# A change to a kernel

A Trainium2 kernel in Tile for eight cores. Each change is traced through the code before it is run; then its result is given, and at the end why.

## The inputs

From the reference program:

~~~python
kernel_name = 'mk_macaron_d1_jaxref_r2_a0cfcf'
_drawn_inputs = setup_float32
def setup_float32(seed: int=0):
    np.random.seed(seed)
    _w = jnp.asarray
    def _L0_attn_setup():
        import jax, jax.numpy as jnp
        import numpy as np
        import math
        B, T, E = (1, 1024, 512)
        H = 16
        D = E // H
        L = 64
        key = jax.random.key(0)
        ks = jax.random.split(key, 7)
        s = lambda fan: 1.0 / math.sqrt(fan)
        return {'hidden_states': jax.random.normal(ks[0], (B, T, E), dtype=jnp.float32), 'Wq': jax.random.normal(ks[1], (E, E), dtype=jnp.float32) * s(E), 'Wk_down': jax.random.normal(ks[2], (L, E), dtype=jnp.float32) * s(E), 'Wv_down': jax.random.normal(ks[3], (L, E), dtype=jnp.float32) * s(E), 'q_to_latent': jax.random.normal(ks[4], (H, D, L), dtype=jnp.float32) * s(D), 'v_up': jax.random.normal(ks[5], (H, L, D), dtype=jnp.float32) * s(L), 'Wout': jax.random.normal(ks[6], (E, E), dtype=jnp.float32) * s(E)}
    _L0_attn_in = _L0_attn_setup()
    def _L0_ffn_setup():
        import jax, jax.numpy as jnp
        import numpy as np
        CAPACITY_RATIO = 0.75
        key = jax.random.key(0)
        k1, k2, k3 = jax.random.split(key, 3)
        B, L, D = (4, 4096, 512)
        x = jax.random.normal(k1, (B, L, D), dtype=jnp.float32)
        w_router = jax.random.normal(k2, (D,), dtype=jnp.float32) * 0.02
        w_block = jax.random.normal(k3, (D, D), dtype=jnp.float32) * 0.02
        return {'x': x, 'w_router': w_router, 'w_block': w_block}
    _L0_ffn_in = _L0_ffn_setup()
    _d = {'L0_attn_hidden_states': _L0_attn_in['hidden_states'], 'L0_attn_Wq': _L0_attn_in['Wq'], 'L0_attn_Wk_down': _L0_attn_in['Wk_down'], 'L0_attn_Wv_down': _L0_attn_in['Wv_down'], 'L0_attn_q_to_latent': _L0_attn_in['q_to_latent'], 'L0_attn_v_up': _L0_attn_in['v_up'], 'L0_attn_Wout': _L0_attn_in['Wout'], 'L0_ffn_w_router': _L0_ffn_in['w_router'], 'L0_ffn_w_block': _L0_ffn_in['w_block']}
    _x0 = _d['L0_attn_hidden_states']
    _d['L0_attn_hidden_states'] = jax.random.normal(jax.random.fold_in(jax.random.key(0), 1), (8, 1024, 512), dtype=_x0.dtype)
    del _x0
    return _d
def setup_float32(seed=0):
    import zlib
    import numpy as np
    out = dict(_drawn_inputs(seed))
    spreads = {}
    factors = {}
    for name, (base, spread) in spreads.items():
        noise = np.random.default_rng([zlib.crc32(name.encode()), seed]).standard_normal(out[name].shape)
        drawn = base * np.exp(spread * noise) if base else spread * noise
        out[name] = jnp.asarray(drawn.astype(out[name].dtype))
    for name, factor in factors.items():
        out[name] = (out[name] * factor).astype(out[name].dtype)
    return out
def setup_inputs():
    return {k: jnp.asarray(v).astype(jnp.bfloat16) for k, v in setup_float32(0).items()}
~~~

## The kernel

This version passes the check below. Parts that the changes do not touch are left out, as marked.

~~~python
from concourse import bass, mybir
from concourse.libnrt import PhysicalAddress, get_dma_mask_from_physical, logical_to_physical_core_id
F = mybir.dt.float32
B = mybir.dt.bfloat16
AF = mybir.ActivationFunctionType
ALU = mybir.AluOpType
AX = mybir.AxisListType
PSUM = bass.MemoryType.PSUM
ET = mybir.EngineType
T, E, H, D, L = 1024, 512, 16, 32, 64
NT, KT_, NCH, CW = 8, 4, 4, 256
KSEL = 768
WARM0, WARM1 = 2.7, 4200
EPS = 1e-5
def input_shard_spec():
    return {"L0_attn_hidden_states": (("core_a", "core_b", "hbm"), None, None)}
QD = 5
GPOOL = set()
GAP = 0.3
DPG = 0
H1P = -29
WCN = 1
WCP = -31
F1P = -20
DPK = 59
H2P = 642
H2DEP = ["avlast"]
POSTP = (100, 102, 54, 64)
TKP = (570, 575, 580)
PTP = 590
POSTS = 5
POSTF = (642, 645, 646, 700)
class Sched:
    LAT = {"PE": 0.2, "ACT": 0.17, "DVE": 0.15, "POOL": 0.15, "SP": 2.2}
    SLOTS = {"ms": 2, "cx": 1, "lg3": 1, "lg2": 1, "s": 5}
    SWITCH = 0.108
    HOLD = {"PE": 0.25, "ACT": 0.6, "DVE": 0.8, "POOL": 0.6, "SP": 0.3}
    def __init__(self):
        self.ops, self.ready_keys, self.by_key = [], {}, {}
    def ext(self, key, t):
        self.ready_keys[key] = t
    phase = 0
    last = "lg_62"
    def op(self, eng, cost, fn, r=(), w=(), alloc=None, free=None, prio=0.0, mode=0, cols=0, ph=None):
        ph = self.phase if ph is None else ph
        r = list(r) + (["X"] if ph else []) + (["Y"] if ph == 2 else [])
        o = dict(eng=eng, ph=ph, cost=cost, fn=fn, r=list(r), w=list(w), alloc=alloc, free=list(free or ()), prio=prio, mode=mode, id=len(self.ops), cols=cols)
        for k in o["w"]:
            self.by_key.setdefault(k, []).append(o["id"])
        self.ops.append(o)
        return o
    def run(self, dummy=None, warm=3900, between=None):
        ops = self.ops
        key_deps = []
        users = {}
        for o in ops:
            d = set()
            for k in o["r"]:
                if k in self.by_key:
                    d |= {i for i in self.by_key[k] if i != o["id"]}
                else:
                    assert k in self.ready_keys, k
            key_deps.append(d)
        nleft = [len(d) for d in key_deps]
        succ = [[] for _ in ops]
        for i, d in enumerate(key_deps):
            for j in d:
                succ[j].append(i)
        rt = [max([self.ready_keys.get(k, 0.0) for k in o["r"]] + [0.0]) for o in ops]
        freers = {}
        for o in ops:
            for f in o["free"]:
                freers.setdefault(f, []).append(o["id"])
        tag_of = {o["alloc"][1]: o["alloc"][0] for o in ops if o["alloc"]}
        slots = {t: [0.0] * n for t, n in self.SLOTS.items()}
        pend_free = {f: len(v) for f, v in freers.items()}
        free_t = {}
        eng_t = {"PE": 0.0, "ACT": 0.0, "DVE": 0.0, "POOL": 0.0, "SP": 0.0}
        pe_mode = 0
        cand = {e: set() for e in eng_t}
        for o in ops:
            if nleft[o["id"]] == 0:
                cand[o["eng"]].add(o["id"])
        order, done = [], 0
        hist = []
        eng_x = 0
        dstop = False
        while done < len(ops):
            best = None
            for e, t in eng_t.items():
                cs = []
                for i in cand[e]:
                    o = ops[i]
                    s = max(t, rt[i])
                    if o["alloc"]:
                        av = slots[o["alloc"][0]]
                        if not av:
                            continue
                        s = max(s, min(av))
                    cs.append((s, o["prio"], i))
                if not cs:
                    continue
                b = min(cs)
                while True:
                    lim = b[0] + (1.0 if b[1] < 0 else self.HOLD[e]) * ops[b[2]]["cost"]
                    up = [x for x in cs if x[1] < b[1] - 3 and x[0] < lim]
                    if not up:
                        break
                    b = min(up, key=lambda x: (x[1], x[0]))
                if best is None or b[:2] < best[:2]:
                    best = b
            assert best is not None, "scheduler stuck"
            s, _, i = best
            o = ops[i]
            e = o["eng"]
            if e == "PE" and dummy is not None and not dstop:
                t = eng_t["PE"]
                if s - t > GAP and t > dummy[2]:
                    recent = sum(c for (x, c) in hist if x > t - 3.41)
                    if recent < warm:
                        order.append((t, -1, None, eng_x))
                        eng_t["PE"] = t + dummy[0] + (self.SWITCH if pe_mode else 0)
                        pe_mode = 0
                        hist.append((t, dummy[1]))
                        continue
            cost = o["cost"]
            if e == "PE":
                if o["mode"] != pe_mode:
                    cost += self.SWITCH
                    pe_mode = o["mode"]
                hist.append((s, o["cols"]))
                if len(hist) > 200:
                    hist = hist[-100:]
            end = s + cost
            eng_t[e] = end
            order.append((s, i, o, o["ph"]))
            if "X" in o["w"] or "Y" in o["w"]:
                eng_x += 1
                if eng_x == 2:
                    for e2 in ("PE", "DVE"):
# ... lines 141 to 157 left out
        def emit(ph):
            for s, i, o, p in order:
                if p == ph:
                    (dummy[3] if o is None else o["fn"])()
# ... lines 162 to 166 left out
    def op(self, eng, cost, fn, **kw):
        fn()
def kernel(tc, ins, outs):
    nc = tc.nc
    V, S, G, PE, SP = nc.vector, nc.scalar, nc.gpsimd, nc.tensor, nc.sync
# ... lines 172 to 174 left out
    with tc.tile_pool(name="cst", bufs=1) as cst:
        wk_cm = tc.tile_pool(name="wk", bufs=2, reuse_waits="tile")
        wk = wk_cm.__enter__()
        psM_cm = tc.tile_pool(name="psM", bufs=1, space=PSUM, reuse_waits="tile")
        psM = psM_cm.__enter__()
        psS_cm = tc.tile_pool(name="psS", bufs=5, space=PSUM, reuse_waits="tile")
        ps = psS_cm.__enter__()
        su_cm = tc.tile_pool(name="su", bufs=1, reuse_waits="tile")
        su = su_cm.__enter__()
        x_sb = [su.tile([128, 2, E], B, name=f"x{i}") for i in range(4)]
        wcol = cst.tile([128, KT_, 2], B, name="wcol")
# ... lines 186 to 188 left out
        wb = wk.tile([128, KT_, E], B, name="wb", tag="x2", bufs=2)
        SP.dma_start(out=wb[:], in_=ins["L0_ffn_w_block"][:, :].rearrange("(k p) e -> p k e", p=128))
        q2l = su.tile([128, 4, L], B, name="q2l")
        SP.dma_start(out=q2l[:], in_=ins["L0_attn_q_to_latent"][:, :, :].rearrange("h d l -> (h d) l").rearrange("(a p) l -> p a l", p=128))
        wo_n = wk.tile([128, KT_, E], B, name="wo_n", tag="x2", bufs=2)
        wow = cst.tile([128, 4, 2], B, name="wow")
        xw = cst.tile([128, 2, 2], F, name="xw")
        nsw = cst.tile([128, 1], F, name="nsw")
        thr = [cst.tile([128, 2], F, name=f"thr{c}") for c in range(NCH - 1)]
        vup = cst.tile([128, H, D], B, name="vup")
        SP.dma_start(out=vup[64:128, :, :], in_=ins["L0_attn_v_up"][:, :, :].rearrange("h l d -> l h d"))
        wbc = cst.tile([128, E], B, name="wbc")
        SP.dma_start(out=wbc[:], in_=ins["L0_ffn_w_router"][:].unsqueeze(0).to_broadcast([128, E]))
        G.memset(wcol[:, :, 1], 1.0)
        mhalf = cst.tile([128, 8], F, name="mhalf")
        V.memset(mhalf[:], -0.5)
        ones = cst.tile([128, 128], B, name="ones")
        V.memset(ones[:], 1.0)
        ident = cst.tile([128, 128], B, name="ident")
        G.affine_select(out=ident[:], in_=ones[:], compare_op=ALU.is_equal, fill=0.0, base=0, pattern=[[-1, 128]], channel_multiplier=1)
        identf = cst.tile([128, 128], F, name="identf")
        G.tensor_copy(out=identf[:], in_=ident[:])
        tri = cst.tile([128, 128], B, name="tri")
        G.affine_select(out=tri[:], in_=ones[:], compare_op=ALU.is_gt, fill=0.0, base=0, pattern=[[1, 128]], channel_multiplier=-1)
        zeros = cst.tile([128, 240], B, name="zeros")
        V.memset(zeros[:], 0.0)
        onem = cst.tile([128, 128], B, name="onem")
        V.memset(onem[:], 1.0 / E)
        dum = cst.tile([128, 1], F, name="dum")
        S.activation(out=dum[:], in_=mhalf[:, 0:1], func=AF.Gelu_apprx_tanh)
        wc = cst.tile([128, KT_, E], B, name="wc")
        wqT = cst.tile([128, KT_, E], B, name="wqT")
        wlT = cst.tile([128, KT_, 128], B, name="wlT")
        q2lT = cst.tile([64, 512], B, name="q2lT")
        woT = cst.tile([128, 4, E], B, name="woT")
        x1 = [cst.tile([128, E], F, name=f"x1_{i}") for i in range(NT)]
# ... lines 225 to 229 left out
        s1 = cst.tile([128, NT], F, name="s1")
        s2 = cst.tile([128, NT], F, name="s2")
        srow2 = cst.tile([128, T], F, name="srow2")
        Gb = [cst.tile([128, NT, CW], B, name=f"Gb{c}") for c in range(NCH)]
        Kc = [cst.tile([128, 4, CW], B, name=f"K{c}") for c in range(NCH)]
        Qc = [cst.tile([128, 4, CW], B, name=f"Q{c}") for c in range(NCH)]
        Vt = [cst.tile([128, H, 33], B, name=f"V{i}") for i in range(NT)]
        for i in range(NT):
            G.memset(Vt[i][:, :, 32:33], 1.0)
        yu = [cst.tile([128, 2, E], B, name=f"yu{c}") for c in range(NCH)]
        dl = [cst.tile([128, 2, E], B, name=f"dl{c}") for c in range(NCH)]
        recs = cst.tile([128, NCH, 4, 2, 4], F, name="recs")
        ms_cm = tc.manual_schedule(engines={ET.PE, ET.Activation, ET.DVE, ET.Pool, ET.SP})
        ms_cm.__enter__()
        tiles = {}
        cxb = psM.tile([128, 512], F, name="cxb", tag="cx")
# ... lines 246 to 248 left out
        def mm(n, N):
            return n * max(N / 1950.0, 0.026)
        def dps(N):
            return 0.07 + 1.04e-3 * N
        def aps(N):
            return 0.06 + 0.835e-3 * N
        def evict(eng, out, in_):
            if eng == "ACT":
                S.copy(out=out, in_=in_)
            else:
                V.tensor_copy(out=out, in_=in_)
        def ecost(eng, N):
            return aps(N) if eng == "ACT" else dps(N)
        def pt(pool, shape, dt, key, tag, bufs=None):
            kw = {} if bufs is None else {"bufs": bufs}
            tiles[key] = pool.tile(shape, dt, name=key, tag=tag, **kw)
            return tiles[key]
        def ptt(shape, dt, key, tag):
# ... lines 267 to 269 left out
            full = psL().tile([128, n, 512], F, name=key, tag=tag)
# ... lines 271 to 273 left out
                w *= d
            ap = ap[:, 0:w]
            if len(shape) == 3:
                ap = ap.rearrange("p (a b) -> p a b", b=shape[2])
            tiles[key] = ap
            return ap
        def wt(shape, dt, key, tag=None, bufs=None, pool=None):
            if key not in tiles:
                kw = {} if bufs is None else {"bufs": bufs}
                if tag is not None:
                    kw["tag"] = tag
                tiles[key] = (pool or wk).tile(shape, dt, name=key, **kw)
            return tiles[key]
        def keep_warm():
            PE.matmul(cxb[:, 264:504], lhsT=zeros[:, 0:128], rhs=zeros[:], start=False, stop=True, skip_group_check=True)
        NBN = 8
        mv = cst.tile([128, NT, 2], F, name="mv1")
        ssq = cst.tile([128, NT], F, name="ssq")
        ve1 = cst.tile([128, NT], F, name="ve1")
        rstd1 = cst.tile([128, NT], F, name="rstd1")
        sumw = cst.tile([128, 1], F, name="sumw")
        tmp1 = cst.tile([128, NT], F, name="tmp1")
        cms = su.tile([128, E], B, name="cms")
        xT = [wk.tile([128, 2, KT_, 128], B, name=f"xT{i}", tag="cn" if i < 3 else "gl", bufs=3 if i < 3 else 4) for i in range(4)]
        srow = su.tile([128, T], F, name="srow")
        for i in range(4):
            sc.ext(f"x{i}", 3.5 + 0.77 * i)
        for k, t in (("wb", 7.3), ("wlT", 9.6), ("wqT", 11.4), ("woT", 13.2), ("q2l", 8.0), ("vup", 9.0), ("wcol", 4.5), ("wo_n", 16.0)):
            sc.ext(k, t)
        def f():
            wu = pt(ps, [128, 512], F, "wu", "s")
            for r in range(27):
                PE.matmul(wu[:, 0:128], lhsT=ones[:], rhs=ones[:], start=True, stop=True)
            dm = cxb[:, 264:504]
            PE.matmul(dm, lhsT=zeros[:, 0:128], rhs=zeros[:], start=True, stop=True)
        sc.op("PE", 2.6, f, alloc=("s", "wu"), free=["wu"], prio=-100)
        def scp_alloc():
            tiles["scp"] = cxb[:, 0:16].rearrange("p (a b) -> p a b", b=2)
        for i2 in range(4):
            def f(i2=i2):
                tp = pt(ps, [128, 2, KT_, 128], B, f"xtp{i2}", "s")
                for a in range(2):
                    for k in range(KT_):
                        PE.transpose(tp[:, a, k, :], x_sb[i2][:, a, k * 128:(k + 1) * 128], ident[:])
            sc.op("PE", 0.7, f, r=[f"x{i2}"], w=[f"xtp{i2}"], alloc=("s", f"xtp{i2}"), prio=-50 + i2)
            e = "ACT"
            def f(i2=i2, e=e):
                evict(e, xT[i2][:], tiles[f"xtp{i2}"][:])
            sc.op(e, ecost(e, 1024), f, r=[f"xtp{i2}"], w=[f"xT{i2}"], free=[f"xtp{i2}"], prio=-50 + i2)
            for a in range(2):
                i = i2 * 2 + a
                if i < NBN:
                    def f(i=i):
                        st = su.tile([128, 6], F, name=f"st1_{i}", tag="st", bufs=4)
                        V.bn_stats(out=st[:], in_=x_sb[i // 2][:, i % 2, :])
                        V.bn_aggr(out=mv[:, i, :], in_=st[:])
                    sc.op("DVE", 0.68, f, r=[f"x{i2}"], w=["mvA"], prio=-40 + i)
                else:
                    def f(i=i):
                        jk = su.tile([128, E], B, name=f"jk{i}", tag="jk", bufs=2)
                        S.activation(out=jk[:], in_=x_sb[i // 2][:, i % 2, :], func=AF.Square, accum_out=ssq[:, i:i + 1])
                    sc.op("ACT", 0.62, f, r=[f"x{i2}"], w=["ssq"], prio=-45 + i)
            def f(i2=i2):
                if i2 == 0:
                    scp_alloc()
                for a in range(2):
                    for k in range(KT_):
                        PE.matmul(tiles["scp"][:, i2 * 2 + a, :], lhsT=xT[i2][:, a, k, :], rhs=wcol[:, k, :], start=(k == 0), stop=(k == KT_ - 1))
            sc.op("PE", 0.3, f, r=[f"xT{i2}", "wcol"] + (["sc0"] if i2 else []), w=["scp"] + (["sc0"] if i2 == 0 else []), alloc=("cx", "scp") if i2 == 0 else None, prio=-60)
        def f():
            V.tensor_scalar(out=ve1[:, 0:NBN], in0=mv[:, 0:NBN, 1], scalar1=EPS, scalar2=None, op0=ALU.add)
        sc.op("DVE", 0.07, f, r=["mvA"], w=["ve1a"], prio=-30)
        def f():
            G.tensor_tensor(out=rstd1[:, 0:NBN], in0=ve1[:, 0:NBN], in1=mhalf[:, 0:NBN], op=ALU.pow)
        sc.op("POOL", 1.3, f, r=["ve1a"], w=["rstd1"], prio=-30)
        def f():
            swp = pt(psM, [128, 1], F, "swp", "ms", 2)
            for k in range(KT_):
                PE.matmul(swp[:], lhsT=wcol[:, k, 0:1].to_broadcast([128, 128]), rhs=ones[:, 0:1], start=(k == 0), stop=(k == KT_ - 1))
        sc.op("PE", 0.11, f, r=["wcol"], w=["swp"], alloc=("ms", "swp"), prio=-30)
        sc.op("DVE", 0.07, lambda: V.tensor_copy(out=sumw[:], in_=tiles["swp"][:]), r=["swp"], w=["sumw"], free=["swp"], prio=-30)
        def f():
            V.tensor_scalar(out=tmp1[:], in0=mv[:, :, 0], scalar1=sumw[:, 0:1], scalar2=None, op0=ALU.mult)
            V.tensor_tensor(out=tmp1[:], in0=tiles["scp"][:, :, 0], in1=tmp1[:], op=ALU.subtract)
        sc.op("DVE", 0.28, f, r=["mvA", "sumw", "scp"], w=["tmp1"], free=["scp"], prio=-30)
        sc.op("DVE", 0.1, lambda: V.tensor_tensor(out=s1[:], in0=tmp1[:], in1=rstd1[:], op=ALU.mult), r=["tmp1", "rstd1"], w=["s1"], prio=-30)
        for kk in range(4):
            def f(kk=kk):
                cm = pt(ps, [128, E], F, "cm", "s") if kk == 0 else tiles["cm"]
                PE.matmul(cm[:], lhsT=onem[:], rhs=wb[:, kk, :], start=(kk == 0), stop=(kk == KT_ - 1))
            sc.op("PE", 0.43, f, r=["wb"] + ([f"cm{kk - 1}"] if kk else []), w=[f"cm{kk}"], alloc=("s", "cm") if kk == 0 else None, prio=-25, cols=512)
        sc.op("ACT", 0.48, lambda: S.copy(out=cms[:], in_=tiles["cm"][:]), r=["cm3"], w=["cms"], free=["cm"], prio=-25)
        for k in range(KT_):
            e = "POOL" if k < WCN else "DVE"
            sc.op(e, 1.1 if k < WCN else 0.34, lambda k=k, e=e: (G if e == "POOL" else V).tensor_tensor(out=wc[:, k, :], in0=wb[:, k, :], in1=cms[:], op=ALU.subtract),
                  r=["cms"], w=["wc"], prio=WCP)
        def wtrans(key, dst, srcs, dep, prio, parts=128):
            def f():
                tq = pt(ps, [parts, E], B, "tw" + key, "s")
                for a in range(4):
                    PE.transpose(tq[:, a * 128:(a + 1) * 128], srcs[a], ident[:])
            sc.op("PE", 0.27, f, r=[dep], w=["tw" + key], alloc=("s", "tw" + key), prio=prio, cols=512)
            sc.op("ACT", 0.48, lambda: S.copy(out=dst, in_=tiles["tw" + key][:]), r=["tw" + key], w=[key], free=["tw" + key], prio=prio)
        wtrans("q2lT", q2lT[:], [q2l[:, a, :] for a in range(4)], "q2l", -10, 64)
        wqk = ["wqT"]
        wok = ["woT"]
        for h in range(4):
            def f(h=h):
                rp = pt(ps, [128, CW], F, f"rpa{h}", "s")
                for i in range(2):
                    ii = h * 2 + i
                    PE.matmul(rp[:, i * 128:(i + 1) * 128], lhsT=s1[:, ii:ii + 1].to_broadcast([128, 128]), rhs=identf[:], start=True, stop=True)
            sc.op("PE", 0.53, f, r=["s1"], w=[f"rpa{h}"], alloc=("s", f"rpa{h}"), prio=(-30, -22, -12, -12)[h], cols=1024)
            e = "DVE" if h == 0 else "ACT"
            sc.op(e, 0.33, lambda h=h, e=e: evict(e, srow[:, h * CW:(h + 1) * CW], tiles[f"rpa{h}"][:]), r=[f"rpa{h}"], w=[f"srow{h}"], free=[f"rpa{h}"], prio=(-30, -22, -12, -12)[h])
        for i in range(NT):
            p = -15 if i < 2 else H1P
            for kk in range(2):
                def f(i=i, kk=kk):
                    hp = pt(ps, [128, E], F, f"h1_{i}", "s") if kk == 0 else tiles[f"h1_{i}"]
                    for k in (2 * kk, 2 * kk + 1):
                        PE.matmul(hp[:], lhsT=xT[i // 2][:, i % 2, k, :], rhs=wc[:, k, :], start=(k == 0), stop=(k == KT_ - 1))
                sc.op("PE", 0.53, f, r=[f"xT{i // 2}", "wc"] + ([f"h1a{i}"] if kk else []), w=[f"h1{'ab'[kk]}{i}"], alloc=("s", f"h1_{i}") if kk == 0 else None, prio=p + 0.1 * i, cols=1024)
            def f(i=i):
                g = wt([128, E], B, f"g1_{i}", "g1", 8, su)
                S.activation(out=g[:], in_=tiles[f"h1_{i}"][:], func=AF.Gelu_apprx_tanh, scale=rstd1[:, i:i + 1])
            sc.op("ACT", 0.58, f, r=[f"h1b{i}", "rstd1"], w=[f"g1_{i}", "gelus"], free=[f"h1_{i}"], prio=p + 0.1 * i)
        def rank_ops(pref, s_col, srow_, c, pf, pool, prio, need, gcopies):
            o = c * CW
            g = lambda: wt([128, NT, CW], B, f"G{pref}{c}", "G", gcopies, pool)
            def fe():
                eq = wt([128, 2, 128], B, f"eq{pref}{c}", "eq", 4, pool)
                for a in range(2):
                    i = 2 * c + a
                    V.tensor_scalar(out=eq[:, a, :], in0=srow_[:, i * 128:(i + 1) * 128], scalar1=s_col[:, i:i + 1], scalar2=None, op0=ALU.is_equal)
            sc.op("DVE", 0.26, fe, r=need(c, [2 * c]), w=[f"eq0{pref}{c}"], prio=prio)
            def fm():
                eq = tiles[f"eq{pref}{c}"]
                G.affine_select(out=eq[:], in_=eq[:], compare_op=ALU.is_gt, fill=0.0, base=0, pattern=[[0, 2], [1, 128]], channel_multiplier=-1)
            sc.op("POOL", 0.36, fm, r=[f"eq0{pref}{c}"], w=[f"eq{pref}{c}"], prio=prio)
            for Jp in range(4):
                def f(Jp=Jp, eng=None):
                    gg = g()
                    for J in (2 * Jp, 2 * Jp + 1):
                        w = min(max((J + 1) * 128 - o, 0), CW)
                        if w > 0:
                            eng.tensor_scalar(out=gg[:, J, :w], in0=srow_[:, o:o + w], scalar1=s_col[:, J:J + 1], scalar2=None, op0=ALU.is_lt)
                        if w < CW:
                            eng.tensor_scalar(out=gg[:, J, w:], in0=srow_[:, o + w:o + CW], scalar1=s_col[:, J:J + 1], scalar2=None, op0=ALU.is_le)
                e = "POOL" if (c, Jp) in GPOOL else "DVE"
                sc.op(e, (0.42 if Jp != c else 0.5) if e == "DVE" else 0.9, lambda f=f, e=e: f(eng=V if e == "DVE" else G), r=need(c, [2 * Jp]) + (["Q0_1"] if c >= 2 and e == "DVE" else []), w=[f"G{pref}{c}_{Jp}"], prio=prio)
            def f():
                cnt = pt(psM, [128, 2], F, f"cnt{pref}{c}", "ms", 2)
                gg, eq = tiles[f"G{pref}{c}"], tiles[f"eq{pref}{c}"]
                for a in range(2):
                    for J in range(NT):
                        PE.matmul(cnt[:, a:a + 1], lhsT=gg[:, J, a * 128:(a + 1) * 128], rhs=ones[:, 0:1], start=(J == 0), stop=False)
                    PE.matmul(cnt[:, a:a + 1], lhsT=eq[:, a, :], rhs=ones[:, 0:1], start=False, stop=True)
            sc.op("PE", 0.48, f, r=[f"eq{pref}{c}"] + [f"G{pref}{c}_{j}" for j in range(4)], w=[f"cnt{pref}{c}"], alloc=("ms", f"cnt{pref}{c}"), prio=prio)
        def ffn1_out(c, prio):
            sl = slice(2 * c, 2 * c + 2)
            rank_ops("a", s1, srow, c, None, su, prio, lambda c_, J: ["s1", f"srow{c_}"], 3)
            a1 = su.tile([128, 2], F, name=f"a1{c}")
            c1 = su.tile([128, 2], F, name=f"c1{c}")
            c0 = su.tile([128, 2], F, name=f"c0{c}")
            def f():
                V.tensor_scalar(out=a1[:], in0=tiles[f"cnta{c}"][:], scalar1=KSEL - 0.5, scalar2=0.5, op0=ALU.is_lt, op1=ALU.mult)
                V.scalar_tensor_tensor(out=c1[:], in0=a1[:], scalar=0.5, in1=rstd1[:, sl], op0=ALU.subtract, op1=ALU.mult)
                V.tensor_tensor(out=c0[:], in0=c1[:], in1=mv[:, sl, 0], op=ALU.mult)
                V.tensor_scalar(out=c1[:], in0=c1[:], scalar1=-1.0, scalar2=1.0, op0=ALU.mult, op1=ALU.add)
            sc.op("DVE", 0.72, f, r=[f"cnta{c}", "rstd1"], w=[f"a1{c}"], free=[f"cnta{c}"], prio=prio)
            for a in range(2):
                i = 2 * c + a
                e = "DVE" if c == 0 else "POOL"
                def f(a=a, i=i, e=e):
                    y = wt([128, E], F, f"y1_{i}", "y1", 2, su)
                    (V if e == "DVE" else G).tensor_scalar(out=y[:], in0=x_sb[c][:, a, :], scalar1=c1[:, a:a + 1], scalar2=c0[:, a:a + 1], op0=ALU.mult, op1=ALU.add)
                sc.op(e, 0.4 if e == "DVE" else 0.75, f, r=[f"a1{c}"], w=[f"y{i}"], prio=prio)
                def f(a=a, i=i):
                    V.scalar_tensor_tensor(out=x1[i][:], in0=tiles[f"g1_{i}"][:], scalar=a1[:, a:a + 1], in1=tiles[f"y1_{i}"][:], op0=ALU.mult, op1=ALU.add)
                sc.op("DVE", 0.66, f, r=[f"y{i}", f"g1_{i}"], w=[f"x1_{i}"], prio=prio)
        def stat_ops(key, c, ap, dep, prio):
            for j in range(2):
                def f(j=j):
                    st = wt([128, 2, 6], F, f"bs{key}{c}", "bs", 4)
                    V.bn_stats(out=st[:, j, :], in_=ap(j))
                sc.op("DVE", 0.61, f, r=dep(j), w=[f"bs{key}{c}{j}"], prio=prio)
            def f():
                mv_ = wt([128, 2, 2], F, f"mv{key}{c}", "mv", 4)
                st = tiles[f"bs{key}{c}"]
                for j in range(2):
                    V.bn_aggr(out=mv_[:, j, :], in_=st[:, j, :])
                ve = wt([128, 2], F, f"ve{key}{c}", "ve", 4)
                V.tensor_scalar(out=ve[:], in0=mv_[:, :, 1], scalar1=EPS, scalar2=None, op0=ALU.add)
            sc.op("DVE", 0.36, f, r=[f"bs{key}{c}0", f"bs{key}{c}1"], w=[f"st{key}{c}0", f"st{key}{c}1"], prio=prio)
            def f():
                rs = wt([128, 2], F, f"rs{key}{c}", "rs", 4)
                G.tensor_tensor(out=rs[:], in0=tiles[f"ve{key}{c}"][:], in1=mhalf[:, 0:2], op=ALU.pow)
            sc.op("POOL", 0.67, f, r=[f"st{key}{c}0", f"st{key}{c}1"], w=[f"rs{key}{c}"], prio=prio)
        def tr_ops(key, src, dep, prio, eng="DVE"):
            if eng == "SP":
                for a in range(2):
                    def f(a=a):
                        xt = wt([128, KT_, 2, 128], B, f"xt{key}", "xtb" if key[0] == "b" else "xt", 4 if key[0] == "b" else 3)
                        SP.dma_start_transpose(out=xt[:, :, a, :], in_=src()[:, a, :])
                    sc.op("SP", 1.17, f, r=dep(a), w=[f"xt{key}", f"xt{key}{a}"], prio=prio)
                return
            for a in range(2):
                def f(a=a):
                    tp = pt(psM, [128, KT_, 128], B, f"tp{key}{a}", "ms", 2)
                    for k in range(KT_):
                        PE.transpose(tp[:, k, :], src()[:, a, k * 128:(k + 1) * 128], ident[:])
                sc.op("PE", 0.27, f, r=dep(a), w=[f"tp{key}{a}"], alloc=("ms", f"tp{key}{a}"), prio=prio, cols=512)
                def f(a=a):
                    xt = wt([128, KT_, 2, 128], B, f"xt{key}", "xtb" if key[0] == "b" else "xt", 4 if key[0] == "b" else 3)
                    evict(eng, xt[:, :, a, :], tiles[f"tp{key}{a}"][:])
                sc.op(eng, ecost(eng, 512), f, r=[f"tp{key}{a}"], w=[f"xt{key}", f"xt{key}{a}"], free=[f"tp{key}{a}"], prio=prio)
        def qkv(c, prio, eng="DVE", teng="SP"):
            stat_ops("l", c, lambda j: x1[2 * c + j][:], lambda j: [f"x1_{2 * c + j}"], prio)
            for j in range(2):
                def f(j=j):
                    xa = wt([128, 2, E], B, f"xa{c}", "xa", 2)
                    V.tensor_scalar(out=xa[:, j, :], in0=x1[2 * c + j][:], scalar1=tiles[f"mvl{c}"][:, j, 0:1], scalar2=tiles[f"rsl{c}"][:, j:j + 1], op0=ALU.subtract, op1=ALU.mult)
                sc.op("DVE", 0.46, f, r=[f"rsl{c}"], w=[f"xa{c}{j}"], prio=prio)
            tr_ops(f"a{c}", lambda: tiles[f"xa{c}"], lambda a: [f"xa{c}{a}"], prio, teng)
            xt = lambda k: tiles[f"xta{c}"][:, k, :, :].rearrange("p a b -> p (a b)")
            def f():
                lp = pt(psM, [128, CW], F, f"lp{c}", "ms", 2)
                for k in range(KT_):
                    PE.matmul(lp[:], lhsT=wlT[:, k, :], rhs=xt(k), start=(k == 0), stop=(k == KT_ - 1))
            sc.op("PE", mm(4, 256), f, r=[f"xta{c}", "wlT"], w=[f"lp{c}"], alloc=("ms", f"lp{c}"), prio=prio, cols=1024)
            def f():
                lat = wt([128, CW], B, f"lat{c}", "lat", 2)
                evict("DVE", lat[:], tiles[f"lp{c}"][:])
# ... lines 508 to 510 left out
                    def f(hq=hq, a=a):
                        qp = pt(psM, [128, 2, CW], F, f"qp{c}{hq}", "ms", 2) if a == 0 else tiles[f"qp{c}{hq}"]
                        q = hq * 2 + a
                        for k in range(KT_):
                            PE.matmul(qp[:, a, :], lhsT=wqT[:, k, q * 128:(q + 1) * 128], rhs=xt(k), start=(k == 0), stop=(k == KT_ - 1))
                    sc.op("PE", mm(4, 256), f, r=[f"xta{c}"] + wqk + ([f"qp{c}{hq}0"] if a else []), w=[f"qp{c}{hq}{a}"], alloc=("ms", f"qp{c}{hq}") if a == 0 else None, prio=prio + hq, cols=1024)
                sc.op("DVE", dps(512), lambda hq=hq: evict("DVE", Qc[c][:, 2 * hq:2 * hq + 2, :], tiles[f"qp{c}{hq}"][:]), r=[f"qp{c}{hq}1"], w=[f"Q{c}_{hq}"], free=[f"qp{c}{hq}"], prio=prio + hq)
                def f(hq=hq):
                    kp = pt(psM, [128, 2, CW], F, f"kp{c}{hq}", "ms", 2)
                    for a in range(2):
                        q = hq * 2 + a
                        PE.matmul(kp[:, a, :], lhsT=q2lT[:, q * 128:(q + 1) * 128], rhs=tiles[f"lat{c}"][0:64, :], start=True, stop=True)
# ... lines 523 to 525 left out
                def f(j=j):
                    vp = pt(psM, [128, E], F, f"vp{c}{j}", "ms", 2)
                    PE.matmul(vp[:], lhsT=tiles[f"lat{c}"][64:128, j * 128:(j + 1) * 128], rhs=vup[64:128, :, :].rearrange("p h d -> p (h d)"), start=True, stop=True)
                sc.op("PE", mm(1, 512), f, r=[f"lat{c}", "vup"], w=[f"vp{c}{j}"], alloc=("ms", f"vp{c}{j}"), prio=prio + 1, cols=256)
                sc.op(eng, ecost(eng, 512), lambda j=j: evict(eng, Vt[2 * c + j][:, :, 0:32], tiles[f"vp{c}{j}"][:].rearrange("p (h d) -> p h d", d=32)), r=[f"vp{c}{j}"], w=[f"V{2 * c + j}"], free=[f"vp{c}{j}"], prio=prio + 1)
        def ffn2(c, pf):
            sc.phase = (0, 1, 1, 2)[c]
            mm = lambda n, N: n * N / 1300.0
            for j in range(2):
                for kk in range(2):
                    def f(j=j, kk=kk):
                        if kk == 0 and c in (0, 2):
                            pt(psM, [128, E], F, f"h2_{c}{j}", "ms", 2)
                        elif kk == 0 and j == 0:
                            t = psL().tile([128, 3, 512], F, name=f"h2_{c}", tag="lg3")
                            tiles[f"h2_{c}0"], tiles[f"h2_{c}1"] = t[:, 0, :], t[:, 1, :]
                        hp = tiles[f"h2_{c}{j}"]
                        for k in (2 * kk, 2 * kk + 1):
                            PE.matmul(hp if c in (1, 3) else hp[:], lhsT=tiles[f"xtb{c}"][:, k, j, :], rhs=wc[:, k, :], start=(k == 0), stop=(k == KT_ - 1))
                    al = None if kk else ("ms", f"h2_{c}{j}") if c in (0, 2) else ("lg3", f"h2_{c}") if j == 0 else None
                    sc.op("PE", mm(2, 512), f, r=[f"xtb{c}{j}"] + (H2DEP if c == 0 else []) + ([f"h2_{c}{j}0"] if kk else [f"h2_{c}00"] if j and c in (1, 3) else []), w=[f"h2_{c}{j}{kk}"], alloc=al, prio=pf if c else H2P, cols=1024)
                def f(j=j):
                    g = wt([128, 2, E], B, f"gl{c}", "gl", 4)
                    S.activation(out=g[:, j, :], in_=tiles[f"h2_{c}{j}"] if c in (1, 3) else tiles[f"h2_{c}{j}"][:], func=AF.Gelu_apprx_tanh, scale=2.0)
# ... lines 550 to 553 left out
            def f():
                wp = pt(psM, [128, 4, 2], F, "wowp", "ms", 2)
                for q in range(4):
                    for k in range(KT_):
                        PE.matmul(wp[:, q, :], lhsT=wo_n[:, k, q * 128:(q + 1) * 128], rhs=wcol[:, k, :], start=(k == 0), stop=(k == KT_ - 1))
            sc.op("PE", 0.45, f, r=["wo_n", "wcol"], w=["wowp"], alloc=("ms", "wowp"), prio=300)
            def f():
                V.tensor_copy(out=wow[:], in_=tiles["wowp"][:])
                V.tensor_scalar(out=nsw[:], in0=sumw[:], scalar1=-1.0 / E, scalar2=None, op0=ALU.mult)
# ... lines 563 to 566 left out
        def sw_mm(cT_):
            for j in range(2):
                for q in range(4):
                    PE.matmul(tiles["sw"][:, 2 * j:2 * j + 2], lhsT=cT_[:, q, j, :], rhs=wow[:, q, :], start=(q == 0), stop=(q == 3))
        def post(c, prio, st, pf):
# ... lines 572 to 580 left out
                    def f(q=q):
                        tp = ptt([128, 2, 128], B, f"ctp{c}{q}", "ms" if q < 3 else "lg2")
                        for a in range(2):
                            PE.transpose(tp[:, a, :], tiles[f"cn{c}"][:, a, q * 128:(q + 1) * 128], ident[:])
# ... lines 585 to 588 left out
                    def f(j=j, qq=qq):
                        op = pt(psM, [128, E], F, f"op{c}{j}", "ms", 2) if qq == 0 else tiles[f"op{c}{j}"]
                        for q in (2 * qq, 2 * qq + 1):
                            PE.matmul(op[:], lhsT=cT()[:, q, j, :], rhs=woT[:, q, :], start=(q == 0), stop=(q == 3))
# ... lines 593 to 595 left out
                def f():
                    tiles["sw"] = cxb[:, 506:510]
                    sw_mm(cT())
# ... lines 599 to 603 left out
            else:
                A, rawc, mu2, ssq3 = (cst.tile(sh, F, name=n) for sh, n in (([128, 2, 2], "A3"), ([128, 2], "rawc"), ([128, 2], "mu2"), ([128, 2], "ssq3")))
                mvf, vef, rsf = (cst.tile(sh, F, name=n) for sh, n in (([128, 2, 2], "mvf3"), ([128, 2], "vef3"), ([128, 2], "rsf3")))
# ... lines 607 to 609 left out
                def f():
                    V.tensor_tensor(out=A[:], in0=tiles["sw"].rearrange("p (j k) -> p j k", j=2), in1=xw[:], op=ALU.add)
                    V.tensor_scalar(out=mvf[:, :, 0], in0=A[:, :, 1], scalar1=1.0 / E, scalar2=None, op0=ALU.mult)
                    V.tensor_tensor(out=mu2[:], in0=mvf[:, :, 0], in1=mvf[:, :, 0], op=ALU.mult)
                sc.op("DVE", 0.4, f, r=["sw", "xw"], w=["mu2"], prio=prio + st)
                sc.op("DVE", 0.13, lambda: V.scalar_tensor_tensor(out=rawc[:], in0=A[:, :, 1], scalar=nsw[:, 0:1], in1=A[:, :, 0], op0=ALU.mult, op1=ALU.add), r=["mu2", "wow"], w=["rawc"], prio=prio + st)
                def f():
                    V.scalar_tensor_tensor(out=vef[:], in0=ssq3[:], scalar=1.0 / E, in1=mu2[:], op0=ALU.mult, op1=ALU.subtract)
                    V.tensor_scalar(out=vef[:], in0=vef[:], scalar1=0.0, scalar2=EPS, op0=ALU.max, op1=ALU.add)
# ... lines 619 to 622 left out
            def f():
                rh = wt([128, 2], F, f"rh{c}", "rh", 2)
                V.tensor_scalar(out=rh[:], in0=tiles[f"rsf{c}"][:], scalar1=0.5, scalar2=None, op0=ALU.mult)
            sc.op("DVE", 0.07, f, r=[f"rsf{c}"], w=[f"rh{c}"], prio=prio + 1.5 * st)
            for j in range(2):
                def f(j=j):
                    xn = wt([128, 2, E], B, f"xn{c}", "xn", 4)
                    V.tensor_scalar(out=xn[:, j, :], in0=x2()[:, j, :], scalar1=tiles[f"mvf{c}"][:, j, 0:1], scalar2=tiles[f"rh{c}"][:, j:j + 1], op0=ALU.subtract, op1=ALU.mult)
# ... lines 631 to 633 left out
                def f():
                    sp_ = pt(psM, [128, 2, 2], F, f"sp{c}", "ms", 2)
                    for j in range(2):
                        for k in range(KT_):
                            PE.matmul(sp_[:, j, :], lhsT=tiles[f"xtb{c}"][:, k, j, :], rhs=wcol[:, k, :], start=(k == 0), stop=(k == KT_ - 1))
# ... lines 639 to 645 left out
        def psL():
            if not psL_box:
                psS_cm.__exit__(None, None, None)
                psL_cm = tc.tile_pool(name="psL", bufs=1, space=PSUM, reuse_waits="tile")
                psL_box.append((psL_cm, psL_cm.__enter__()))
            return psL_box[0][1]
        slot = 0
# ... lines 653 to 674 left out
        def group(c, g, cap, k):
# ... lines 676 to 683 left out
            def f():
                lg = pt(psL(), [128, cap, 512], F, f"lg_{k}", f"lg{cap}")
                for b in range(2):
                    for u, (q, sp, j) in enumerate(g):
                        N = 128 if (dg[u] and b) else CW
                        PE.matmul(lg[:, u, b * CW:b * CW + N], lhsT=Kc[sp][32 * j:32 * j + 32, q, b * 128:(b + 1) * 128],
                                  rhs=Qc[c][32 * j:32 * j + 32, q, CW - N:CW], start=True, stop=True)
# ... lines 691 to 697 left out
                def f(u0=u0, u1=u1, w=w):
                    p = wt([128, cap, 512], B, f"p_{k}", f"p{cap}", 3)
                    S.activation(out=p[:, u0:u1, :w], in_=tiles[f"lg_{k}"][:, u0:u1, :w], func=AF.Exp, scale=0.125)
# ... lines 701 to 704 left out
                    def f(u0=u0, u1=u1):
                        v = tiles[f"p_{k}"][:, u0:u1, :].rearrange("p n (b w) -> p n b w", w=256)[:, :, :, 0:128]
                        G.affine_select(out=v, in_=v, pattern=[[0, u1 - u0], [0, 2], [1, 128]], compare_op=ALU.is_ge, fill=0.0, base=0, channel_multiplier=-1)
# ... lines 708 to 719 left out
                def f(q=q, us=us, first=first):
                    cx = cxv
                    p = tiles[f"p_{k}"]
                    for b in range(2):
                        for u, sp, j in us:
                            for tt in range(2):
                                if dg[u] and b and not tt:
                                    continue
                                o = b * CW + (0 if (dg[u] and b) else tt * 128)
                                PE.matmul(cx[:, tt, j, :], lhsT=p[:, u, o:o + 128], rhs=Vt[2 * sp + b][:, 4 * q + j, :],
                                          start=first, stop=True, skip_group_check=True)
                                first = False
# ... lines 732 to 734 left out
                def f2(f=f, nd=nd):
                    f()
                    for _ in range(nd):
                        keep_warm()
# ... lines 739 to 741 left out
                    def f(q=q):
                        cn = wt([128, 2, E], B, f"cn{c}", "cn", 3)
                        cx = cxv
                        V.reciprocal(out=recs[:, c, q, :, :], in_=cx[:, :, :, 32])
                        V.tensor_tensor(out=cn[:, :, q * 128:(q + 1) * 128].rearrange("p a (j d) -> p a j d", d=32), in0=cx[:, :, :, 0:32],
                                        in1=recs[:, c, q, :, :].unsqueeze(3).to_broadcast([128, 2, 4, 32]), op=ALU.mult)
# ... lines 748 to 750 left out
            def f():
                rp = ptt([128, CW], F, f"rpb{m}", "ms" if m < 3 else "lg3")
                for a in range(2):
                    i = 2 * m + a
                    PE.matmul(rp[:, a * 128:(a + 1) * 128], lhsT=s2[:, i:i + 1].to_broadcast([128, 128]), rhs=identf[:], start=True, stop=True)
            sc.op("PE", 0.53, f, r=[f"s2_{m}"], w=[f"rpb{m}"], alloc=("ms" if m < 3 else "lg3", f"rpb{m}"), prio=prio)
            sc.op("DVE", dps(256), lambda: evict("DVE", srow2[:, m * CW:(m + 1) * CW], tiles[f"rpb{m}"][:]), r=[f"rpb{m}"], w=[f"srow2_{m}"], free=[f"rpb{m}"], prio=prio)
            def cmp(c, J):
                o = c * CW
                w = min(max((J + 1) * 128 - o, 0), CW)
                if w > 0:
                    V.tensor_scalar(out=Gb[c][:, J, :w], in0=srow2[:, o:o + w], scalar1=s2[:, J:J + 1], scalar2=None, op0=ALU.is_lt)
                if w < CW:
                    V.tensor_scalar(out=Gb[c][:, J, w:], in0=srow2[:, o + w:o + CW], scalar1=s2[:, J:J + 1], scalar2=None, op0=ALU.is_le)
            def f():
                eq = wt([128, 2, 128], B, f"eqb{m}", f"eqb{m}", 1, cst)
                for a in range(2):
                    i = 2 * m + a
                    V.scalar_tensor_tensor(out=eq[:, a, :], in0=srow2[:, i * 128:(i + 1) * 128], scalar=s2[:, i:i + 1], in1=tri[:], op0=ALU.is_equal, op1=ALU.mult)
# ... lines 770 to 774 left out
        def part(c, prio):
            def f():
                cnt = pt(psM, [128, 2], F, f"cntp{c}", "ms", 2)
                eq = tiles[f"eqb{c}"]
                for a in range(2):
                    for J in range(6):
                        PE.matmul(cnt[:, a:a + 1], lhsT=Gb[c][:, J, a * 128:(a + 1) * 128], rhs=ones[:, 0:1], start=(J == 0), stop=False)
                    PE.matmul(cnt[:, a:a + 1], lhsT=eq[:, a, :], rhs=ones[:, 0:1], start=False, stop=True)
            sc.op("PE", 0.38, f, r=[f"Gb{c}", f"eqb{c}"], w=[f"cntp{c}"], alloc=("ms", f"cntp{c}"), prio=prio)
            sc.op("DVE", 0.1, lambda: V.tensor_scalar(out=thr[c][:], in0=tiles[f"cntp{c}"][:], scalar1=-1.0, scalar2=KSEL - 0.5, op0=ALU.mult, op1=ALU.add), r=[f"cntp{c}"], w=[f"thr{c}"], free=[f"cntp{c}"], prio=prio)
        def mix(c, prio):
            sc.phase = 1 if c < 1 else 2
            def f():
                cnt = ptt([128, 2], F, f"cntb{c}", "lg2")
                for a in range(2):
                    if c < 3:
                        for J in (6, 7):
                            PE.matmul(cnt[:, a:a + 1], lhsT=Gb[c][:, J, a * 128:(a + 1) * 128], rhs=ones[:, 0:1], start=(J == 6), stop=(J == 7))
                        continue
                    for J in range(NT):
                        PE.matmul(cnt[:, a:a + 1], lhsT=Gb[c][:, J, a * 128:(a + 1) * 128], rhs=ones[:, 0:1], start=(J == 0), stop=False)
                    PE.matmul(cnt[:, a:a + 1], lhsT=tiles[f"eqb{c}"][:, a, :], rhs=ones[:, 0:1], start=False, stop=True)
            sc.op("PE", 0.48 if c == 3 else 0.12, f, r=[f"Gx{c}", f"thr{c}"] if c < 3 else [f"Gb{c}", f"eqb{c}"], w=[f"cntb{c}"], alloc=("lg2", f"cntb{c}"), prio=prio)
            sel = cst.tile([128, 2], F, name=f"sel{c}")
            tiles[f"sel{c}"] = sel
            def f():
                if c < 3:
                    V.tensor_tensor(out=sel[:], in0=tiles[f"cntb{c}"][:], in1=thr[c][:], op=ALU.is_lt)
                else:
                    V.tensor_scalar(out=sel[:], in0=tiles[f"cntb{c}"][:], scalar1=KSEL - 0.5, scalar2=None, op0=ALU.is_lt)
            sc.op("DVE", 0.1, f, r=[f"cntb{c}"], w=[f"sel{c}"], free=[f"cntb{c}"], prio=prio)
            sc.phase = 1 if c == 0 else 2
            def f():
                for a in range(2):
                    V.tensor_scalar(out=mine[c][:, a, :], in0=dl[c][:, a, :], scalar1=tiles[f"sel{c}"][:, a:a + 1], scalar2=None, op0=ALU.mult)
                V.tensor_tensor(out=mine[c][:], in0=mine[c][:], in1=yu[c][:], op=ALU.add)
# ... lines 811 to 813 left out
        def close_su():
            su_cm.__exit__(None, None, None)
            tl_cm = tc.tile_pool(name="tl", bufs=1, reuse_waits="tile")
            tl_ = tl_cm.__enter__()
            box["tl"] = tl_cm
            box["every"] = [tl_.tile([128, 7, 2, E], B, name=f"ev{c}") for c in range(3)]
        sc.op("SP", 0.01, close_su, r=[f"x1_{i}" for i in range(NT)] + ["wo_done"], w=["su_closed"], prio=5000)
        qkv(0, -28, "ACT", "ACT")
        ffn1_out(1, F1P)
        qkv(1, -5, "ACT", "ACT")
        for c in (2, 3):
# ... lines 825 to 841 left out
        def enter_cc():
            box["ev3"] = [wk.tile([128, 2, E], B, name=f"ev3_{r}", tag=tag, bufs=n) for r, (tag, n) in enumerate((("xa", 2), ("xa", 2), ("xt", 3), ("xt", 3), ("xt", 3), ("cn", 3), ("cn", 3)))]
            box["whole"] = [e[:] for e in box["every"]] + [e[:] for e in box["ev3"]]
            box["cm"] = tc.collective(replica_groups=[list(range(8))], shared_outs=box["whole"], sems=2 * NCH)
            box["cc"] = box["cm"].__enter__()
# ... lines 847 to 849 left out
        fl = cst.tile([128, 4], F, name="fl")
        okb = cst.tile([128, 1], B, name="okb")
        flg = cst.tile([1, 1], mybir.dt.int32, name="flg")
        rv = recs[:].rearrange("p c q a j -> p (c q a j)")
        def reduce_recs(o, lo, hi):
            V.tensor_reduce(out=fl[:, o:o + 1], in_=rv[:, lo:hi], axis=AX.X, op=ALU.min)
            V.tensor_reduce(out=fl[:, o + 2:o + 3], in_=rv[:, lo:hi], axis=AX.X, op=ALU.add)
        cns = [f"cn{c}_{q}" for c in range(NCH) for q in range(4)]
        sc.op("DVE", 0.4, lambda: reduce_recs(0, 0, 120), r=cns[:-1], w=["fl0"], prio=645)
        def f():
            reduce_recs(1, 120, 128)
            V.tensor_scalar(out=fl[:, 0:2], in0=fl[:, 0:2], scalar1=1e-20, scalar2=None, op0=ALU.is_ge)
            V.scalar_tensor_tensor(out=fl[:, 0:2], in0=fl[:, 2:4], scalar=1e20, in1=fl[:, 0:2], op0=ALU.is_le, op1=ALU.mult)
            V.tensor_tensor(out=okb[:], in0=fl[:, 0:1], in1=fl[:, 1:2], op=ALU.mult)
        sc.op("DVE", 0.4, f, r=cns + ["fl0", "cT3"], w=["okb"], prio=635)
        def f():
            tiles["okp"] = cxb[0:1, 504:505]
            PE.matmul(cxb[0:1, 504:505], lhsT=okb[:], rhs=ones[:, 0:1], start=True, stop=True, skip_group_check=True)
# ... lines 868 to 870 left out
        def between(body):
            box["ms"].__exit__(None, None, None)
            cnt = nc.values_load(flg[0:1, 0:1], engines=[ET.PE, ET.Activation, ET.DVE, ET.Pool, ET.SP], min_val=0, max_val=128)
            with tc.If(cnt == 128, preferred_fallthrough_block=True) as cmp:
                with tc.manual_schedule(engines={ET.PE, ET.Activation, ET.DVE, ET.Pool}):
                    body()
            with cmp.Else():
                slow()
                body()
            box["ms"] = tc.manual_schedule(engines={ET.PE, ET.Activation, ET.DVE, ET.Pool, ET.SP})
            box["ms"].__enter__()
        def slow():
            e0 = wk.tile([128, 3, 512], B, name="se0", tag="p3", bufs=3)[:].rearrange("p a b -> p (a b)")
# ... lines 884 to 887 left out
            cnS = wk.tile([128, 2, 512], B, name="se1", tag="p2", bufs=3)
            cTS = wk.tile([128, 2, 512], B, name="se2", tag="p2", bufs=3)[:].rearrange("p a b -> p (a b)").rearrange("p (q a d) -> p q a d", q=4, a=2)
            x2S = [wk.tile([128, 3, 512], B, name=f"se{3 + j}", tag="p3", bufs=3)[:, 0:2, :].rearrange("p a b -> p (a b)").bitcast(F) for j in range(2)]
            G.memset(maskb, 0.0)
            G.affine_select(out=maskb, in_=maskb, compare_op=ALU.is_ge, fill=-1e30, base=0, pattern=[[-1, 128]], channel_multiplier=1)
            for c in range(NCH):
                for q in range(4):
                    for j in range(4):
                        js = slice(32 * j, 32 * j + 32)
                        for tt in range(2):
                            N = c * CW + (tt + 1) * 128
                            col = (q * 4 + j) * 2 + tt
                            lg = psL().tile([128, 2, 512], F, name="slg", tag="lg2")
# ... lines 901 to 906 left out
                for q in range(4):
                    first = True
                    for j in range(4):
                        js = slice(32 * j, 32 * j + 32)
                        mp = psM.tile([128, CW], F, name="smp", tag="ms", bufs=2)
# ... lines 912 to 915 left out
                        for sp in range(c + 1):
                            d = sp == c
                            lg = psL().tile([128, 2, 512], F, name="slt", tag="lg2")
# ... lines 919 to 936 left out
                for a in range(2):
                    tp = psM.tile([128, 4, 128], B, name="stp", tag="ms", bufs=2)
# ... lines 939 to 941 left out
                for j in range(2):
                    op = psM.tile([128, E], F, name="sop", tag="ms", bufs=2)
# ... lines 944 to 950 left out
                for j in range(2):
# ... lines 952 to 958 left out
                    tp = psM.tile([128, KT_, 128], B, name="sxt", tag="ms", bufs=2)
# ... lines 960 to 963 left out
                    sp_ = psM.tile([128, 2], F, name="ssp", tag="ms", bufs=2)
# ... lines 965 to 977 left out
        cst_s = {"st": cst.tile([128, 12], F, name="sst")}
# ... lines 979 to 1012 left out
~~~

## The check

Each version is built for the chip and then run in the instruction-level simulator with its race detector on. The run must end, and the outputs must be finite and agree with the reference within bounds. A version can fail by a data race, a semaphore race, a deadlock, NaN or inf, wrong values, a read of memory that it has not written, or a refusal by the build. The simulator fills memory that was never written with NaN and refuses most reads of bytes that still belong to an earlier tile. Tile gives a tile its slot at its first write; tiles of one tag take their slots in the order in which the code first writes them, while other ready work may be reordered; a deadlock over slots is found when the kernel is built. The race detector takes semaphore waits and drains, with what follows from them, as order. Queue order serves between TensorE's matmuls and transposes, except in the row-tile case below; on another engine it does not order a compute instruction's write after an earlier compute instruction's read, whatever the distance. It also counts as data races, when nothing orders them, two engines on one PSUM bank and 32-partition quadrant, reads included; two matmuls from different row tiles of one tiling mode into one bank and quadrant; and two Pool instructions in which different Q7 cores both read or both write the same 16 partitions, the cores being counted from each operand's start partition. A wait on an engine's compute instruction covers its earlier compute instructions. Most reads of SBUF or PSUM bytes last written under another tensor's name are refused, padding included.

## Change 1, to the kernel above

~~~diff
--- before.py
+++ after.py
@@ -21,7 +21,7 @@
 H1P = -29
 WCN = 1
 WCP = -31
-F1P = -20
+F1P = -27.5
 DPK = 59
 H2P = 642
 H2DEP = ["avlast"]
~~~

### Trace

1. The diff has one hunk: `F1P = -20` becomes `F1P = -27.5`. The only printed reader is `ffn1_out(1, F1P)`. It feeds `prio=` of chunk 1's ops: `eq0a1`, `eqa1`, `Ga1_0..3`, `cnta1`, `a11`, `y2`, `y3`, `x1_2`, `x1_3`. Tags touched through ordering are `G` (3), `eq` (4) and `y1` (2) in `su`, and `ms` (2) in PSUM. No shape, index or operand changes.

2. What prio does. In `run`, each engine takes `b = min(cs)` on (start, prio, id), then lets `x[1] < b[1] - 3 and x[0] < lim` overtake. Chunk 0's `qkv(0, -28, ...)` has prio -28. Before, -28 < -23 let it overtake a chunk 1 op; now -28 < -30.5 is false, so the earlier start wins. At equal starts -28 still precedes -27.5. Late h1 ops have -28.8 to -28.3 and lose their overtaking right likewise. Emission order may therefore move on PE, DVE and POOL, while the arithmetic stays.

3. Could a chunk 1 op be emitted before its producer? Candidates need `nleft` equal to 0. `Ga1_*` and `eq0a1` read `["s1", "srow1"]`; `srow1` is written by the evict of `rpa1`. `fm` reads `eq0a1`; `cnta1` reads `eqa1` and all four `Ga1_j`. The `a11` op reads `cnta1` and `rstd1`; it also reads `mv`, and `rstd1` comes through `ve1a`, which reads `mvA`. `y2`/`y3` read `a11`; `x1_2` reads `y2` and `g1_2`. Each tile in these bodies has a key, so any order that `run` emits has its bytes written first.

4. PSUM slots. `cnta1` takes one of two `ms` slots through `alloc`, and `a11` frees it. The op `a11` allocates no slot and waits only on `cnta1` and `rstd1`, the latter older. Can two chunk 1 tiles hold both `ms` slots? Among the ops that `F1P` feeds only one such tile exists, so the other slot remains usable by `lp0`, `qp0*`, `kp0*`, `vp0*`, each freed by an eviction. A stuck assert does not follow from an earlier `cnta1`.

5. Slots that `SLOTS` does not count, `y1` with two: first trip y1_0, y1_1 on DVE; next y1_2, y1_3 on POOL. y1_2 reuses y1_0's slot and waits for `x1_0`; y1_3 waits for `x1_1`. Does a POOL wait close a cycle? `x1_0` needs `y0` (DVE for c == 0) and `g1_0`, which needs `wc`, whose k = 0 part is on POOL at `WCP = -31`. That POOL op waits only on `cms` from `wb`, external at 7.3. y1_2 comes behind the statistics, the 1.3 pow, `s1`, `rpa1`, four comparisons and the count, so POOL runs `wc` first by the modelled times. The pow stands ahead through `a11`.

6. Can DVE stall ahead of `x1_0` on POOL work queued behind y1_2? DVE work that needs POOL is `s1` (pow) and xa0 (`rsl0`). `rsl0` needs `stl0`, made from both `x1_0` and `x1_1`, so xa0 stands behind them. `a11` needs `cnta1` and so `eqa1`, which precedes y1_2 by dependency. No cycle appears. The last pair, y1_6 and y1_7, waits on earlier x1 ops; their chunk's prio lies in an omitted line.

7. `G` with three: Ga0, Ga1 and Ga2 fit; a fourth waits for the oldest one's PE count. DVE comparisons for c >= 2 carry `["Q0_1"]`, which derives from `x1_0`, so Ga0's and Ga1's sets are not blocked by Ga2 or Ga3 before then. `eq` has four slots for four chunks: nothing to wait for.

8. The pool changes. `psL()` exits `psS` at first use, and a later `pt(ps, ...)` would fail. Chunk 1's changed ops use `ms`, not `s`. They can only shift other ops: chunk 0's Q and K path may come later, which postpones the first lg tile. The guard on that tile is partly in omitted lines. `close_su` waits on every `x1_{i}` by key and is issued at 5000, so `y1`, `g1` and `x_sb` outlive their readers.

9. Races and banks. Slot reuse and cross-engine reads are ordered by the framework's semaphores whichever order is emitted. `cnta1` writes its own PSUM tile, while `cxb` regions are untouched. The Trainium skill's PSUM page makes two engines on one bank and quadrant collide; the `cnta1` read in `a11` waits on the matmul writing that bank, and two live `ms` tiles have separate banks. Start flags in `cnta1`: column 1's J = 0 clears the bank's bits after column 0 has finished, so its sum is kept.

10. Weighing: the riskiest access is y1_2 on POOL, written into y1_0's slot; the `r=[f"y{i}", f"g1_{i}"]` list of `x1_0` shows that it needs no POOL op behind it. The residual doubt is a slot cycle or pool exit in omitted schedule lines. The forecast is that the kernel passes with a shifted schedule.

Verdict before the run: it passes the check (chance of passing: 86 in 100).

### Result

The version deadlocked.

~~~text
concourse.bass_interp.DeadlockException: Deadlock detected!
Tile y1_2_556 (needed by I-557, InstTensorScalarPtr from kernel.py::450) is waiting for a slot of tag 'y1' of pool 'su' (bufs=2); all of that tag's slots are held by y1_0_504, y1_1_510.
If the tiles on a line above must be live at the same time, raise bufs= for their tag or give some of them another tag.
Core 0, ins I-563, InstTensorScalarPtr from kernel.py::450 deadlocked waiting for instruction I-557, InstTensorScalarPtr from kernel.py::450 to start in instruction I-563
Core 0, ins I-564, InstTensorScalarPtr from kernel.py::453 deadlocked waiting for instruction I-557, InstTensorScalarPtr from kernel.py::450 to complete in instruction I-564
Core 0, ins I-570, InstTensorScalarPtr from kernel.py::453 deadlocked waiting for instruction I-564, InstTensorScalarPtr from kernel.py::453 to start in instruction I-570
Core 0, ins I-594, InstTensorScalarPtr from kernel.py::453 deadlocked waiting for instruction I-570, InstTensorScalarPtr from kernel.py::453 to start in instruction I-594
Core 0, ins I-596, InstBNStats from kernel.py::459 deadlocked waiting for instruction I-570, InstTensorScalarPtr from kernel.py::453 to complete in instruction I-596
Core 0, ins I-596, InstBNStats from kernel.py::459 deadlocked waiting for instruction I-594, InstTensorScalarPtr from kernel.py::453 to start in instruction I-596
Core 0, ins I-598, InstBNStats from kernel.py::459 deadlocked waiting for instruction I-596, InstBNStats from kernel.py::459 to start in instruction I-598
Core 0, ins I-600, InstTensorScalarPtr from kernel.py::453 deadlocked waiting for instruction I-563, InstTensorScalarPtr from kernel.py::450 to complete in instruction I-600
Core 0, ins I-600, InstTensorScalarPtr from kernels/tile_own_5
~~~

## Trying a fix

I-557 is y1_2's write, line 450 on POOL; y1_0_504 and y1_1_510 hold both y1 slots. I-563, y1_3, queues behind it. On DVE, I-564 (x1_2, line 453) needs I-557; I-570 is x1_0, since the chunk 0 statistic I-596 needs its completion, and it stands behind I-564. Thus y1_2 waits for x1_0, x1_0 for x1_2, and x1_2 for y1_2. SLOTS does not count y1. H1P gives g1_2 -28.8, g1_0 only -15; F1P at -27.5 lets x1_2 overtake. I-600, x1_3, needs I-563; its line is cut. One repair is to put x1_{i-2} before y1_i for every i from 2. A key in the y op does this for chunks 2 and 3 as well, without the 4 KiB per partition that bufs=4 would add.

~~~diff
--- before.py
+++ after.py
@@ -449,5 +449,5 @@
                     y = wt([128, E], F, f"y1_{i}", "y1", 2, su)
                     (V if e == "DVE" else G).tensor_scalar(out=y[:], in0=x_sb[c][:, a, :], scalar1=c1[:, a:a + 1], scalar2=c0[:, a:a + 1], op0=ALU.mult, op1=ALU.add)
-                sc.op(e, 0.4 if e == "DVE" else 0.75, f, r=[f"a1{c}"], w=[f"y{i}"], prio=prio)
+                sc.op(e, 0.4 if e == "DVE" else 0.75, f, r=[f"a1{c}"] + ([f"x1_{i - 2}"] if c else []), w=[f"y{i}"], prio=prio)
                 def f(a=a, i=i):
                     V.scalar_tensor_tensor(out=x1[i][:], in0=tiles[f"g1_{i}"][:], scalar=a1[:, a:a + 1], in1=tiles[f"y1_{i}"][:], op0=ALU.mult, op1=ALU.add)
~~~

Each y1 parity now has one live tile in the emitted order, so two slots suffice and x1_0 precedes y1_2 and x1_2. F1P stays at -27.5, and no tile grows. The new edges run only from lower to higher x1 indices and hold no counted PSUM slot, so scheduling should not get stuck. The remaining risk is another uncounted tag, such as xa or xt, or a left-out pool change in the shifted order; passing is more likely. Chance of passing: 83 in 100.

The patched version passed the check.

The run confirms that the version with the added key builds and passes; it was not run on a chip. The patch cures the fault and keeps `F1P = -27.5`. It gives up placing `y2`, `y3`, `x1_2` and `x1_3` as early as that priority alone allows. The edges for chunks 2 and 3 were not tested apart from chunk 1's. Tag `xa`, with two slots, is likewise absent from `SLOTS` and has no such key. The message shows that `x1_0` stood behind `x1_2` on DVE. That the priorities of `g1_0` and `g1_2` put it there is inferred, since the call of `ffn1_out` for chunk 0 is in left-out lines.

## Why change 1 failed

The deciding rule, from the message and the code: a tile that waits for a slot must not wait for a reader queued behind its own consumer. The keys that the y op reads carried producers, not slot releases. Before the change only the order that `run` chose at `F1P = -20` kept the first two readers in front; no key did.

On a chip. The build stops while the instructions are being ordered, so no program exists and nothing reaches a chip.

The trace in hindsight. Step 6 went wrong. It says "DVE work that needs POOL is `s1` (pow) and xa0 (`rsl0`)". That list omits `x1_2`, which reads `r=[f"y{i}", f"g1_{i}"]`, and for c == 1 `y2` runs on POOL. Step 3 itself had noted that `x1_2` reads `y2`. Step 5 had the two slots and the wait of `y1_2` for `x1_0`, but sought the cycle only through POOL's own order.

Step 10 leans on the dependency list of `x1_0`, which says nothing of what is queued ahead of it. Step 3's conclusion holds for producers only.

What would have shown the danger: `"y1", 2` beside a `SLOTS` without `y1`, no key from `x1_0` to `y2`, and `p = -15` against `H1P = -29`, which step 2 did not compare for `g1_0` and `g1_2`. The patched version supplies that key.

To carry over. When a priority change can reorder an engine's queue, check each pool tag that the scheduler does not count: no use of a slot's old tile may stand, directly or through other waits, behind the write that waits for that slot. A consumer of the new tile queued ahead of the old tile's reader on one engine is one such case. An explicit key, an order that something else assures, or enough slots prevents it.
